# A change to a kernel

A Trainium2 kernel in raw Bass. Each change is traced through the code before it is run; then its result is given, and at the end why.

## The inputs

From the reference program:

~~~python
kernel_name = 'mk_flamingo_gated_d1_seqx_r4_b667d5'
~~~

The reference program's inputs, by name, type and shape:

~~~text
x: float32 [4, 512, 256]
ctx_1024: float32 [4, 1601, 256]
itok_BxS_0_511: int32 [4, 512]
g_xattn: float32 [1]
g_ffn: float32 [1]
L0_xattn_Wq: float32 [256, 256]
L0_xattn_Wkv: float32 [512, 256]
L0_xattn_Wo: float32 [256, 256]
L0_ffn_gate_w: float32 [8, 256]
L0_ffn_w1: float32 [8, 256, 1024]
L0_ffn_b1: float32 [8, 1024]
L0_ffn_w2: float32 [8, 1024, 256]
L0_ffn_b2: float32 [8, 256]
~~~

## The kernel

This version passes the check below. Parts that the changes do not touch are left out, as marked.

~~~python
from contextlib import ExitStack, nullcontext
import concourse.bass as bass
from concourse import mybir
P = 128
F32 = mybir.dt.float32
F16 = mybir.dt.float16
BF16 = mybir.dt.bfloat16
I32 = mybir.dt.int32
U8 = mybir.dt.uint8
U32 = mybir.dt.uint32
ALU = mybir.AluOpType
ACT = mybir.ActivationFunctionType
AX_X = mybir.AxisListType.X
HEADS, WIN, TOP_K = 16, 4, 2
EPS = 1e-5
MASKED = -3.0e38
X_SCALE, W_SCALE, H_SCALE = 64.0, 64.0, 4.0
W_UNSCALE = 1.0 / (H_SCALE * W_SCALE) / W_SCALE
def flamingo_layer(nc, x, ctx_in, seg, g_xattn, g_ffn, Wq, Wkv, Wo, gate_w, w1, b1, w2, b2, out):
    B, S, D = x.shape
    CTX = ctx_in.shape[1]
    E, _, F = w1.shape
    T = B * S // P
    TPB = S // P
    HD = D // HEADS
    KC = D // P
    FC = F // P
    NT = T * TOP_K + E - 1
    FULL = T * TOP_K
    N_TOK = B * S
    CHUNKS = CTX // P
    CTX_ROWS = CTX + WIN - 1
    SLOTS, HOME = 8, 4
    LATE = T - 4
    SEEN = T - 5
    UNITS = 4 * E
    UC = KC * F // 2
    assert TPB == 4 and KC == 2 and FC == 8 and T == 16 and UNITS == 2 * T and D == 256
    XD = D + E
    b2_split = nc.dram_tensor("b2_split", (2, E, D), F16).ap()
    xd = nc.dram_tensor("tokens_split", (N_TOK, XD), F32).ap()
    kv_near = [nc.dram_tensor(f"near_rows_{b}", (P, 2 * D), F32).ap() for b in range(B)]
    kv_all = nc.dram_tensor("all_rows", (B * CTX_ROWS, 2 * D), F32).ap()
# ... lines 44 to 53 left out
    with ExitStack() as ctx:
        def sb(name, shape, dt):
            return ctx.enter_context(nc.sbuf_tensor(name, shape, dt))
        def sem(name):
            return ctx.enter_context(nc.semaphore(name))
# ... lines 59 to 61 left out
        WT = sb("WT", [P, 2, KC, D], F32)
# ... lines 63 to 74 left out
        ident16 = sb("ident16", [P, P], F16)
# ... lines 76 to 139 left out
        def over(i, *dims, spare=spare):
            names = " ".join("abc"[:len(dims)])
            n = 1
            for d in dims:
                n *= d
            return spare[:, i:i + n].rearrange(f"p ({names}) -> p {names}", **dict(zip("abc", dims)))
# ... lines 146 to 197 left out
        xg16 = [g[:, 0:D].bitcast(F16) for g in xg]
        xT = [sel0_16[:, 2176 + 512 * i:2688 + 512 * i].rearrange("p (a c) -> p a c", a=4) for i in range(2)]
# ... lines 200 to 205 left out
        ps = ctx.enter_context(nc.psum_tensor("ps", [P, 8, 512], F32))
# ... lines 207 to 223 left out
        kv_bank = [ps[:, i, :] for i in (4, 5, 6, 7)]
        ps_x16 = ps[:, 0, :].bitcast(F16)
        ps_h = [ps[:, 1:3, :].rearrange("p a c -> p (a c)"), ps[:, 3:5, :].rearrange("p a c -> p (a c)")]
        ps_y = [ps[:, 5, :], ps[:, 6, :]]
        names = """unused x_in0 x_in1 x_in2 x_in3 seg_in wkv_in ctx_in0 ctx_in1 wraw_in small_in w_in0 w_in1 consts cast_consts
            seg_f seg_top_ok seg_top_ps segt_ps segt_ok seg_max_ok seg_flag win_ok
            wkvT_ps wkvT_ok0 wkvT_ok1 ctxT_ps ctxT_ok kv_ps kv_ok kv_out0 kv_out1 kv_out2 kv_out3
            wT_ps wT_ok small_ps small_T gates_t b2_in b2_hi_ok b2_lo_ok b2_rows_in b2_split_out
            g_ctx g_ctxT_ps g_ctxT g_kv_ps g_kv g_stored
            stats1 aggr1 var1 rstd1_ok shift1_ok xn_ok xnT_ps xnT_ok q_ps sel_in0 sel_in1 sel_in2 sel_in3 sel_in4 sel_in5 sel_in6 sel_in7
            kprod scored masked topped shifted exped summed inverted prob_ok v_ok v_ok_dve aT_ps aT_ok o_ps
            x1_ok stats2 aggr2 var2_ok rstd2_ok shift2_ok x2_ok x2_last x2hi_ok xsplit_ok xd_out0 xd_out1 xd_out2 x2T_ps x2T_ok logit_ps logit_ok
            w_hi_ok w_lo_ok out_in
            rt shifts_ok rt_exp comb_ok rt_ps b2_zeroed row_ps row_ok pad_hot_ok pad_ps pad_ok span_ps span_ok from_ps from_ok prev_ok tables list_ps tile_ps tile_ok prev_ps comb_in
            slot_w_ok gathered0 gathered1 gathered2 gathered3 xT_ps xT_ok h_ps silu_ok hhi_ok hlo_ok y_half y_ps y_low_ok y_ok scattered out_done""".split()
        s = {n: sem(n) for n in names}
        block = ctx.enter_context(nc.Block())
        def wait(eng, name, value):
            if not isinstance(value, int) or value > 0:
                eng.wait_ge(s[name], value)
        def slot(u):
            c = u % SLOTS
            if c < HOME:
                return sel[:, c, :, :]
            spot = 16 + 2 * (c - HOME)
            return w_parts[:, spot:spot + 2, :, :].rearrange("p u a c -> p (u a c)").bitcast(F32)\
                .rearrange("p (j c) -> p j c", j=WIN)
        def tiles_in(t, *lags):
            return [0 <= t + lag < T for lag in lags]
        def expert_steps(step, lead, lag):
            for q in range(-lead, NT + lag):
                step(q, q % 4, lambda d: 0 <= q + d < NT)
        def turned_at(u):
            return ps_x2T[:, 0:256] if u < LATE else ps[:, 2 * (u % 2), 0:256]
        def logits_at(u):
            return ps_logit[:, 0:E] if u < LATE or u % 2 else ps[:, 1, 0:E]
        def x2T_at(u):
            return x2T[:, :, :] if u < LATE else late_x2T[:, u % 2, :, :]
        def split_at(u):
            return xsplit[:, u % 3, :] if u < T - 3 else late_split[:, u - T + 3, :]
        def norm_call(u):
            return u // 2 if u < LATE else u - LATE // 2
        def inverse(some):
            return r_rs[:, some].rearrange("p (t o) -> p t o", o=1).to_broadcast([P, some.stop - some.start, E])
        def tile_count(eng):
            return eng.value_load(tiles_i[0:1, 0:1], min_val=FULL, max_val=NT)
        def filled(eng, tiles, q):
            return eng.If(tiles > q) if q >= FULL else nullcontext()
        def at(v):
            return slice(v, v + 1) if isinstance(v, int) else bass.ds(v, 1)
        def spread_mid(ap, n):
            return ap.rearrange("p (o c) -> p o c", o=1).to_broadcast([P, n, ap.shape[1]])
        def place(v):
            return w_parts[:, at(v), :, :].rearrange("p u a c -> p (u a c)").bitcast(F32)
        def part(v, a):
            return w_parts[:, at(v), a, :].rearrange("p u c -> p (u c)")
        def unit_places(eng, places, u):
            rank, j = u // 4, u % 4
            if j == 0:
                places[:] = [eng.value_load(order_i[0:1, r:r + 1], min_val=1, max_val=E) if r else 0
                             for r in (rank, rank + 1)]
            before_, own = places
            return own * 4 + (j - 2), before_ * 4 + j if j < 2 else own * 4 + (j - 4)
        def flag(eng):
            eng.wait_ge(s["seg_flag"], 1)
            return eng.value_load(general_i[0:1, 0:1], min_val=0, max_val=1)
        def weights_in(eng, t):
            e, k = t // 2, t % 2
            rows = (w1_rows, w2_rows)[k]
            n = (D, F)[k]
            dst = w_parts[:, 2 * t + 2:2 * t + 4, :, :].rearrange("p u a c -> p (u a c)").bitcast(F32)\
                .rearrange("p (k n) -> p k n", k=n // P)
            eng.dma_start(dst, rows[e * n:e * n + n, :].rearrange("(k p) n -> p k n", p=P)).then_inc(s[f"w_in{k}"], 16)
        @block.sync
        def _(sp):
# ... lines 299 to 303 left out
            def tokens_in(b):
                sp.dma_start(xs[:, TPB * b:TPB * b + TPB, :], x_v[:, TPB * b:TPB * b + TPB, :]).then_inc(s[f"x_in{b}"], 16)
            sp.wait_ge(s["wkv_in"], 16)
            tokens_in(2)
            def chunk(n, done, src, dst):
                sp.dma_start(ctx_g, ctx_rows[bass.ds(src, P), :]).then_inc(s["g_ctx"], 16)
                sp.wait_ge(s["g_kv"], n + 1)
                sp.dma_start(kv_all[bass.ds(dst, P), :], kv_g).then_inc(s["g_stored"], 16)
                wait(sp, "g_stored", done * 16 + 16)
                sp.sem_inc(s["unused"], 1)
# ... lines 314 to 354 left out
                    sp.wait_ge(s["aT_ps"], t - 1)
                    weights_in(sp, t - 7)
            for t in range(T + 2):
                step(t)
            sp.wait_ge(s["comb_ok"], 3)
            sp.dma_start(xd_comb[:, SEEN:T, :], r_comb[:, SEEN:T, :]).then_inc(s["comb_in"], 16)
            sp.wait_ge(s["b2_zeroed"], 1)
            sp.wait_ge(s["b2_split_out"], 32)
            sp.dma_start(b2_rows[0:2, :], b2_split.rearrange("i e n -> i (e n)")).then_inc(s["b2_rows_in"], 16)
            for n in range(3):
                sp.wait_ge(s[f"xd_out{n}"], 16 * ((T - n + 2) // 3))
            sp.wait_ge(s["comb_in"], 32)
            sp.wait_ge(s["out_in"], 16 * T)
            sp.wait_ge(s["rt"], RT_LIST)
            tiles = tile_count(sp)
            wait(sp, "scattered", tiles * 16)
            sp.sem_inc(s["unused"], 1)
        @block.gpsimd
        def _(pool):
            pool.memset(ident[:, :], 0.0).then_inc(s["consts"], 1)
            pool.memset(not_ahead[:, :], 0.0).then_inc(s["consts"], 1)
            pool.memset(ones16[:, :], 1.0).then_inc(s["consts"], 1)
            pool.memset(half[:, :], -0.5).then_inc(s["consts"], 1)
            pool.memset(sixteen[:, :], 16.0).then_inc(s["consts"], 1)
# ... lines 379 to 393 left out
            def first_norms(n, some):
                pool.wait_ge(s["aggr1"], some.stop)
                pool.tensor_scalar(rstd1[:, some], mv1[:, some, 1], EPS, None, ALU.add).then_inc(s["var1"], 1)
                pool.wait_ge(s["var1"], 2 * n - 1)
                pool.tensor_tensor(rstd1[:, some], rstd1[:, some], half[:, some], ALU.pow).then_inc(s["rstd1_ok"], 1)
                pool.wait_ge(s["rstd1_ok"], n)
                pool.tensor_tensor(shift1[:, some], mv1[:, some, 0], rstd1[:, some], ALU.mult).then_inc(s["var1"], 1)
                pool.wait_ge(s["var1"], 2 * n)
                pool.tensor_scalar(shift1[:, some], shift1[:, some], -1.0, None, ALU.mult).then_inc(s["shift1_ok"], 1)
# ... lines 403 to 407 left out
            def values(u):
                pool.wait_ge(s["prob_ok"], u + 1)
                v = slot(u)[:, :, D:2 * D].rearrange("p j (h d) -> p j h d", d=HD)
                pr = prob[:, u % 2, :, :].rearrange("p j (h o) -> p j h o", o=1).to_broadcast([P, WIN, HEADS, HD])
                pool.tensor_tensor(v, v, pr, ALU.mult).then_inc(s["v_ok"], 1)
# ... lines 413 to 442 left out
            def remainder(u):
                pool.wait_ge(s["x2hi_ok"], u + 1)
                pool.tensor_tensor(split_at(u)[:, D:2 * D], x2[:, u % 2, :], split_at(u)[:, 0:D], ALU.subtract)\
                    .then_inc(s["xsplit_ok"], 1)
            def shifts(some, found):
                pool.wait_ge(s["rt"], found)
                first = r_m8[:, some, 0:1].to_broadcast([P, some.stop - some.start, E])
                pool.tensor_tensor(r_tmp[:, some, :], logit[:, some, :], first, ALU.subtract).then_inc(s["shifts_ok"], 1)
# ... lines 451 to 482 left out
            pool.wait_ge(s["rt_exp"], 2)
            pool.wait_ge(s["rt"], RT_CUM)
            late = slice(SEEN, T)
            pool.tensor_scalar(r_p[:, late, :], r_ex[:, late, :], gate2[:, 0:1], None, ALU.mult).then_inc(s["comb_ok"], 1)
            pool.wait_ge(s["comb_ok"], 1)
            pool.tensor_tensor(r_p[:, late, :], r_p[:, late, :], r_m16[:, late, :], ALU.mult).then_inc(s["comb_ok"], 1)
            pool.wait_ge(s["rt"], RT_INVERSE)
            pool.wait_ge(s["comb_ok"], 2)
            pool.tensor_tensor(r_comb[:, late, :], r_p[:, late, :], inverse(late), ALU.mult).then_inc(s["comb_ok"], 1)
# ... lines 492 to 495 left out
            pool.wait_ge(s["comb_in"], 32)
            pool.wait_ge(s["rt"], RT_SLOT)
            tiles = []
            def moe(q, k, live):
                if live(1):
                    if q == -1:
                        pool.wait_ge(s["rt"], RT_LIST)
                        tiles.append(tile_count(pool))
                    with filled(pool, tiles[0] if tiles else None, q + 1):
                        e = pool.value_load(tile_e[0:1, at(q + 1)], min_val=0, max_val=E - 1)
                        pool.wait_ge(s["xT_ps"], q + 2)
                        pool.tensor_tensor(slot_w[:, at(q + 1)], xg[(k + 1) % 4][:, bass.ds(e + D, 1)], valid[:, at(q + 1)],
                                           ALU.mult).then_inc(s["slot_w_ok"], 1)
                if live(4):
                    with filled(pool, tiles[0] if tiles else None, q + 4):
                        wait(pool, "slot_w_ok", q + 1)
                        pool.indirect_dma_start(xg[k], None, xd, bass.IndirectOffsetOnAxis(slot_row[:, at(q + 4)], 0))\
                            .then_inc(s[f"gathered{k}"], 16)
                if live(-1):
                    if q == 1:
                        pool.wait_ge(s["out_in"], 16 * T)
                    with filled(pool, tiles[0] if tiles else None, q - 1):
                        wait(pool, "scattered", q * 16 - 16)
                        pool.wait_ge(s["y_ok"], q)
                        pool.indirect_dma_start(out_rows, bass.IndirectOffsetOnAxis(slot_row[:, at(q - 1)], 0),
                                                y_sb[(k + 3) % 4], None, compute_op=ALU.add).then_inc(s["scattered"], 16)
            expert_steps(moe, 4, 1)
            wait(pool, "scattered", tiles[0] * 16)
            pool.sem_inc(s["unused"], 1)
        @block.scalar
        def _(act):
# ... lines 527 to 542 left out
            def chunk(n):
                act.wait_ge(s["g_ctxT_ps"], n + 1)
                act.activation(ctxT_g.rearrange("p k c -> p (k c)"), ps[:, 6, 0:256], ACT.Copy).then_inc(s["g_ctxT"], 1)
                act.wait_ge(s["g_kv_ps"], n + 1)
                act.activation(kv_g, ps[:, 5, :], ACT.Copy).then_inc(s["g_kv"], 1)
# ... lines 548 to 550 left out
            def keys_values(b):
                act.wait_ge(s["kv_ps"], b + 1)
                act.activation(kv_sb[:, b, :], kv_bank[b], ACT.Copy).then_inc(s["kv_ok"], 1)
            keys_values(0)
            def first_x(u):
                act.wait_ge(s["shift1_ok"], 1 if u < TPB else 2)
                wait(act, "xnT_ps", u - 1)
                act.activation(xn[:, u % 2, :], xs[:, u, :], ACT.Identity, scale=rstd1[:, u:u + 1],
                               bias=shift1[:, u:u + 1]).then_inc(s["xn_ok"], 1)
            def first_turned(u):
                act.wait_ge(s["xnT_ps"], u + 1)
                wait(act, "q_ps", u)
                act.activation(xnT[:, :, :].rearrange("p k c -> p (k c)"), ps_t[:, 0:256], ACT.Copy)\
                    .then_inc(s["xnT_ok"], 1)
            def exponentials(t):
                act.wait_ge(s["shifted"], t + 1)
                act.activation(weight[t % 2].rearrange("p j h -> p (j h)"),
                               score[t % 2].rearrange("p j h -> p (j h)"), ACT.Exp,
                               scale=float(HD) ** -0.5).then_inc(s["exped"], 1)
            def attended(u):
                act.wait_ge(s["aT_ps"], u + 1)
                wait(act, "o_ps", u)
                act.activation(aT[:, :, :].rearrange("p k c -> p (k c)"), ps_a[:, 0:256], ACT.Copy)\
                    .then_inc(s["aT_ok"], 1)
            def second_x(u):
                n, c = u % 2, u % 4
                act.wait_ge(s["shift2_ok"], norm_call(u) + 1)
                wait(act, "x2T_ps", u - 1)
                wait(act, "xsplit_ok", u - 1)
                act.activation(x2[:, n, :], xs[:, u, :], ACT.Identity, scale=rstd2[:, c:c + 1],
                               bias=shift2[:, c:c + 1]).then_inc(s["x2_ok"], 1)
            def first_half(u):
                if u < T - 1:
                    act.wait_ge(s["x2_ok"], u + 1)
                else:
                    act.wait_ge(s["x2_last"], 1)
                if u < T - 3:
                    wait(act, f"xd_out{u % 3}", 16 * (u // 3))
                act.activation(split_at(u)[:, 0:D], x2[:, u % 2, :], ACT.Copy).then_inc(s["x2hi_ok"], 1)
            def token_out(u):
                act.wait_ge(s["xsplit_ok"], u + 1)
                act.dma_start(xd_v[u][:, 0:D], split_at(u).bitcast(F32)).then_inc(s[f"xd_out{u % 3}"], 16)
            def second_turned(u):
                act.wait_ge(s["x2T_ps"], u + 1)
                wait(act, "logit_ps", u if u < LATE else u - 1)
                act.activation(x2T_at(u).rearrange("p k c -> p (k c)"), turned_at(u), ACT.Copy).then_inc(s["x2T_ok"], 1)
            def logits_kept(u):
                act.wait_ge(s["logit_ps"], u + 1)
                act.activation(logit[:, u, :], logits_at(u), ACT.Copy, scale=1.0 / X_SCALE).then_inc(s["logit_ok"], 1)
            def exponentials_of(some, n):
                act.wait_ge(s["shifts_ok"], n)
                act.activation(r_ex[:, some, :], r_tmp[:, some, :], ACT.Exp).then_inc(s["rt_exp"], 1)
# ... lines 603 to 674 left out
            token_out(T - 1)
            act.wait_ge(s["rt"], RT_COMB)
            act.dma_start(xd_comb[:, 0:SEEN, :], r_comb[:, 0:SEEN, :]).then_inc(s["comb_in"], 16)
            exponentials_of(slice(SEEN, T), 2)
# ... lines 679 to 695 left out
            def split_weights(u):
                raw, to = unit_places(act, places, u)
                wait(act, "w_lo_ok", u - 1)
                act.activation(part(to, 0), place(raw), ACT.Copy, scale=W_SCALE).then_inc(s["w_hi_ok"], 1)
            act.wait_ge(s["rt"], RT_ORDER)
            for k in range(2):
                act.wait_ge(s[f"w_in{k}"], 16 * E)
            for u in range(2):
                split_weights(u)
            act.wait_ge(s["xT_ps"], 1)
            act.activation(xT[0].rearrange("p a c -> p (a c)"), ps_x16[:, 0:512], ACT.Copy).then_inc(s["xT_ok"], 1)
            def moe(q, k, live):
                if live(0):
                    n = k % 2
                    with filled(act, tiles, q):
                        e = act.value_load(tile_e[0:1, at(q)], min_val=0, max_val=E - 1)
                        biases = b1T[:, bass.ds(e * FC, FC)]
                        for c in range(FC):
                            if c % 4 == 0:
                                act.wait_ge(s["h_ps"], q * 2 + (c // 4 + 1))
                                wait(act, "hlo_ok", q * 2 - 4 + (c // 4 + 1))
                            act.activation(h32[n][:, c * P:c * P + P], ps_h[n][:, c * P:c * P + P], ACT.Silu,
                                           bias=biases[:, c:c + 1], scale=1.0 / (X_SCALE * W_SCALE))\
                                .then_inc(s["silu_ok"], 1)
                if q < UNITS - 4:
                    split_weights(q + 4)
                if q == 0:
                    act.wait_ge(s["from_ps"], 1)
                    act.activation(e_from[:, :], ps_from[0:E, 0:1], ACT.Copy).then_inc(s["from_ok"], 1)
                    act.wait_ge(s["from_ok"], 1)
                    act.activation(e_prev[:, :], ones16[0:E, :], ACT.Copy, scale=e_from[:, 0:1]).then_inc(s["prev_ok"], 1)
            act.wait_ge(s["rt"], RT_LIST)
            tiles = tile_count(act)
            expert_steps(moe, 2, 0)
        @block.tensor
        def _(pe):
            def spin(n, bank=5):
                for _ in range(n):
                    pe.matmul(ps[:, bank, 0:P], ones16[:, :], ones16[:, :], start=True, stop=True)
# ... lines 735 to 741 left out
            def context_turn(b, bank, first):
                for c in range(KC):
                    mm = pe.transpose(ps[:, bank, first + c * P:first + c * P + P], ctx0[:, b, c * P:c * P + P], ident[:, :])
                return mm
# ... lines 746 to 754 left out
            def keys_values(b):
                pe.wait_ge(s["ctxT_ok"], (b + 1) // 2 + 1)
                for c in range(KC):
                    mm = pe.matmul(kv_bank[b], ctxT[:, b, c, :], WkvT[:, c, :], start=(c == 0), stop=(c == KC - 1))
                mm.then_inc(s["kv_ps"], 1)
# ... lines 760 to 763 left out
            def chunk(n):
                pe.wait_ge(s["g_ctx"], n * 16 + 16)
                for c in range(KC):
                    mm = pe.transpose(ps[:, 6, P * c:P * c + P], ctx_g[:, c * P:c * P + P], ident[:, :])
                mm.then_inc(s["g_ctxT_ps"], 1)
                pe.wait_ge(s["g_ctxT"], n + 1)
                for c in range(KC):
                    mm = pe.matmul(ps[:, 5, :], ctxT_g[:, c, :], WkvT[:, c, :], start=(c == 0), stop=(c == KC - 1))
                mm.then_inc(s["g_kv_ps"], 1)
# ... lines 773 to 783 left out
            def query(u):
                if u == 0:
                    pe.wait_ge(s["wT_ok"], 1)
                pe.wait_ge(s["xnT_ok"], u + 1)
                wait(pe, "kprod", u - 1)
                for c in range(KC):
                    mm = pe.matmul(ps_q[u % 2][:, 0:D], xnT[:, c, :], WqT[:, c, :], start=(c == 0), stop=(c == KC - 1))
                mm.then_inc(s["q_ps"], 1)
            def first_turn(u):
                pe.wait_ge(s["xn_ok"], u + 1)
                wait(pe, "xnT_ok", u)
                for c in range(KC):
                    mm = pe.transpose(ps_t[:, c * P:c * P + P], xn[:, u % 2, c * P:c * P + P], ident[:, :])
                mm.then_inc(s["xnT_ps"], 1)
            def values(u):
                wait(pe, "aT_ok", u)
                for c in range(KC):
                    if u < T - 1:
                        pe.wait_ge(s["v_ok"], u + 1)
                    else:
                        pe.wait_ge(s["v_ok_dve"], c + 1)
                    for j in range(WIN):
                        mm = pe.matmul(ps_a[:, c * P:c * P + P], slot(u)[:, j, D + c * P:D + c * P + P],
                                       ident[:, :], start=(j == 0), stop=(j == WIN - 1))
                mm.then_inc(s["aT_ps"], 1)
            def outputs(u):
                pe.wait_ge(s["aT_ok"], u + 1)
                wait(pe, "x1_ok", u)
                for c in range(KC):
                    mm = pe.matmul(ps_o[:, 0:D], aT[:, c, :], WoT[:, c, :], start=(c == 0), stop=(c == KC - 1))
                mm.then_inc(s["o_ps"], 1)
# ... lines 815 to 830 left out
            def logits(u):
                pe.wait_ge(s["x2T_ok"], u + 1)
                if u == LATE:
                    pe.wait_ge(s["kprod"], T - 1)
                elif u > LATE:
                    pe.wait_ge(s["logit_ok"], u - 1)
                for c in range(KC):
                    mm = pe.matmul(logits_at(u), x2T_at(u)[:, c, :], gateT[:, c, :], start=(c == 0), stop=(c == KC - 1))
                mm.then_inc(s["logit_ps"], 1)
# ... lines 840 to 891 left out
            spin(36)
            pe.wait_ge(s["rt"], RT_CUM)
            last = r_cum[:, :, T - 1:T].rearrange("p e o -> p (e o)")
            pe.matmul(ps_members, ones16[:, :], last, start=True, stop=True).then_inc(s["rt_ps"], 1)
            pe.matmul(ps_row, ones16[:, :], last, start=True, stop=False)
            pe.matmul(ps_row, far_ahead[:, :], r_m16[:, 0, :], start=False, stop=False)
            pe.matmul(ps_row, ident16[:, :], row16[:, :], start=False, stop=True).then_inc(s["row_ps"], 1)
            pe.matmul(ps_base, not_ahead[:, :], r_m16[:, :, :], start=True, stop=False)
            pe.matmul(ps_base, ones16[:, :], r_cum[:, :, :].rearrange("p e t -> p t e"), start=False, stop=True)\
                .then_inc(s["rt_ps"], 1)
            spin(48)
            pe.wait_ge(s["rt"], RT_FIRST)
            pe.matmul(ps_span[0:E, 0:1], r_first[0:1, :], ident[0:1, 0:1], start=True, stop=True)
            pe.matmul(ps_span[0:E, 1:2], r_first[0:1, :], ident[0:1, 0:1], start=True, stop=False)
            pe.matmul(ps_span[0:E, 1:2], r_tf[0:1, :], ident[0:1, 0:1], start=False, stop=True).then_inc(s["span_ps"], 1)
            def rows_into_list(first, last):
                for n in range(first, last):
                    mm = pe.matmul(ps_list[:, 1:NT + 1], row_hot[:, n // 2, :, n % 2], col_tok[:, n // 2, :, n % 2],
                                   start=(n == 0), stop=(n == 2 * T - 1))
                return mm
# ... lines 912 to 916 left out
            spin(8)
            pe.wait_ge(s["rt"], RT_ROWS)
            rows_into_list(0, 8)
            spin(4)
            pe.wait_ge(s["rt"], RT_ROWS + 1)
            rows_into_list(8, 16)
            pe.wait_ge(s["tables"], TABLES)
            pe.matmul(ps_tile[:, NT:2 * NT], e_row[:, :], e_own[:, :], start=True, stop=True)
            pe.matmul(ps_tile[:, 2 * NT:3 * NT], ones16[0:E, :], e_new[:, :], start=True, stop=True)
            pe.wait_ge(s["pad_ok"], 1)
            pe.matmul(ps_tile[:, 0:NT], e_pad[:, :], e_new[:, :], start=True, stop=True).then_inc(s["tile_ps"], 1)
            pe.wait_ge(s["rt"], RT_ROWS + 2)
            rows_into_list(16, 24)
            spin(2)
            pe.wait_ge(s["rt"], RT_ROWS + 3)
            rows_into_list(24, 2 * T).then_inc(s["list_ps"], 1)
            spin(72)
            pe.wait_ge(s["rt"], RT_LIST)
            tiles = tile_count(pe)
            before_of = [pe.alloc_register(f"before_{n}") for n in range(8 + NT - FULL - 4)]
            expert_of = [pe.alloc_register(f"expert_{n}") for n in range(8 + NT - FULL - 4)]
            w_bytes = w_parts[:, :, :, :].rearrange("p u a c -> p (u a c)").bitcast(U8)
            def block_byte(register, top):
                return pe.snap(pe.snap(register, min_val=0, max_val=top) * (4 * 2 * UC * 2))
            def weights_at(first, unit, part, column, n):
                return w_bytes[:, bass.ds(first + (((unit * 2 + part) * UC + column) * 2), n * 2)].bitcast(F16)
            def up_chunk(q, n, c, first):
                products = []
                for kc in range(KC):
                    hi = weights_at(first, kc, 0, c * P, P)
                    lo = weights_at(first, kc, 1, c * P, P)
                    products += [(hi, xT[n][:, kc, :]), (hi, xT[n][:, KC + kc, :]), (lo, xT[n][:, kc, :])]
                for i, (w, xx) in enumerate(products):
                    mm = pe.matmul(ps_h[n][:, c * P:c * P + P], w, xx, start=(i == 0), stop=(i == len(products) - 1))
                if c % 4 == 3:
                    mm.then_inc(s["h_ps"], 1)
            def down_chunk(q, n, c, first, e):
                both = weights_at(first, KC + c // 4, 0, c % 4 * D, 2 * UC).rearrange("p (a c) -> p a c", a=2)[:, :, 0:D]
                rhi = weights_at(first, KC + c // 4, 0, c % 4 * D, D)
                hi, lo = h_hi[n][:, c * P:c * P + P], h_lo[n][:, c * P:c * P + P]
                sides = ps_y[n].rearrange("p (a c) -> p a c", a=2)
                if c < FC - 1:
                    pe.matmul(sides, hi, both, start=(c == 0), stop=False)
                    if c == 0:
                        pe.matmul(ps_y[n][:, 0:D], sixteen[:, :], b2_of(e), start=False, stop=False)
                    mm = pe.matmul(ps_y[n][:, 0:D], lo, rhi, start=False, stop=False)
                    if c == FC // 2 - 1:
                        mm.then_inc(s["y_half"], 1)
                else:
                    pe.matmul(ps_y[n][:, 0:D], lo, rhi, start=False, stop=False)
                    pe.matmul(sides, hi, both, start=False, stop=True).then_inc(s["y_ps"], 1)
            def turn(q):
                pe.wait_ge(s[f"gathered{q % 4}"], 16 * (q // 4 + 1))
                for h in range(4):
                    mm = pe.transpose(ps_x16[:, h * P:h * P + P], xg16[q % 4][:, h * P:h * P + P], ident16[:, :])
                mm.then_inc(s["xT_ps"], 1)
            b2_bytes = b2_rows[:, :].bitcast(U8)
            def b2_of(register):
                return b2_bytes[:, bass.ds(pe.snap(pe.snap(register, min_val=0, max_val=E - 1) * (D * 2)), D * 2)]\
                    .bitcast(F16)
            first_place = []
            def register(t):
                return t % 8 if t < FULL + 4 else 8 + t - FULL - 4
            def registers_for(t):
                n, some = register(t), slice(t, min(t + 4, NT))
                count = some.stop - some.start
                pe.reg_load(before_of[n:n + count], tile_p[0:1, some])
                pe.reg_load(expert_of[n:n + count], tile_e[0:1, some])
            def moe(q, k, live):
                n = (k + 1) % 2
                if q == -2:
                    registers_for(0)
                    first_place.append(block_byte(before_of[0], E))
                if q == 0:
                    pe.wait_ge(s["rt"], RT_PREV)
                    pe.matmul(ps_from[0:E, 0:1], r_prev[0:1, :], ident[0:1, 0:1], start=True, stop=True)\
                        .then_inc(s["from_ps"], 1)
                if q == 2:
                    pe.wait_ge(s["prev_ok"], 1)
                    pe.matmul(ps_prev[:, 0:NT], e_prev[:, :], e_own[:, :], start=True, stop=True)\
                        .then_inc(s["prev_ps"], 1)
                if q == 1:
                    pe.wait_ge(s["b2_rows_in"], 16)
                if k == 3 and q < FULL - 4:
                    pe.wait_ge(s["w_lo_ok"], q + 3)
                if k == 1 and 0 < q < FULL:
                    pe.wait_ge(s["w_lo_ok"], q + 3)
                up, down = before_of[register(min(q + 1, NT - 1))], expert_of[register(max(q - 1, 0))]
                if q + 1 >= FULL:
                    with filled(pe, tiles, q - 1):
                        first = block_byte(down, E - 1)
                        pe.wait_ge(s["hlo_ok"], q * 2)
                        for c in range(FC):
                            down_chunk(q - 1, n, c, first, down)
                    if live(2):
                        with filled(pe, tiles, q + 2):
                            pe.wait_ge(s["xT_ok"], q + 2)
                            turn(q + 2)
                    if live(1):
                        with filled(pe, tiles, q + 1):
                            first = block_byte(up, E)
                            pe.wait_ge(s["xT_ok"], q + 2)
                            for c in range(FC):
                                up_chunk(q + 1, n, c, first)
                else:
                    if q == -1:
                        spin(6)
                    if live(1):
                        up_first = first_place[0] if q == -1 else block_byte(up, E)
                        pe.wait_ge(s["xT_ok"], q + 2)
                    if live(-1):
                        down_first = block_byte(down, E - 1)
                    for c in range(FC):
                        if c % 4 == 0:
                            wait(pe, "hlo_ok", q * 2 - 1 + c // 4)
                        if live(1):
                            up_chunk(q + 1, n, c, up_first)
                        if live(-1):
                            down_chunk(q - 1, n, c, down_first, down)
                        if live(2) and c == TURN_AT:
                            with filled(pe, tiles, q + 2):
                                turn(q + 2)
                if k == 2 and q + 2 < FULL + 4:
                    if q == 2:
                        pe.wait_ge(s["rt"], RT_PLACES)
                    registers_for(q + 2)
                if q == FULL - 4:
                    registers_for(FULL + 4)
            expert_steps(moe, 2, 1)
        @block.vector
        def _(dve):
            v = nc.vector
            dve.wait_ge(s["consts"], 11)
            v.tensor_copy(ident16[:, :], ident[:, :]).then_inc(s["cast_consts"], 1)
            v.tensor_copy(iota[:, :], iota_i[:, :]).then_inc(s["cast_consts"], 1)
            v.tensor_copy(tok_f[:, :], tok_i[:, :]).then_inc(s["cast_consts"], 1)
# ... lines 1053 to 1088 left out
            def first_norm(b):
                dve.wait_ge(s[f"x_in{b}"], 16)
                for t in range(TPB * b, TPB * b + TPB):
                    v.bn_stats(st1[:, t, :], xs[:, t, :]).then_inc(s["stats1"], 1)
                for t in range(TPB * b, TPB * b + TPB):
                    dve.wait_ge(s["stats1"], t + 1)
                    v.bn_aggr(mv1[:, t, :], st1[:, t, :]).then_inc(s["aggr1"], 1)
# ... lines 1096 to 1135 left out
            def residual(u):
                if u == 0:
                    dve.wait_ge(s["gates_t"], 1)
                dve.wait_ge(s["o_ps"], u + 1)
                row = xs[:, u, :]
                v.scalar_tensor_tensor(out=row, in0=ps_o[:, 0:D], scalar=tanh_g[:, 0:1], in1=row,
                                       op0=ALU.mult, op1=ALU.add).then_inc(s["x1_ok"], 1)
                dve.wait_ge(s["x1_ok"], u + 1)
                v.bn_stats(st2[:, :], row).then_inc(s["stats2"], 1)
            def second_moments(u):
                dve.wait_ge(s["stats2"], u + 1)
                wait(dve, "shift2_ok", norm_call(u - 4) + 1 if u >= 4 else 0)
                v.bn_aggr(mv2[:, u % 4, :], st2[:, :]).then_inc(s["aggr2"], 1)
            for t in range(T):
# ... lines 1150 to 1160 left out
            def link(ins):
                done[0] += 1
                ins.then_inc(s["rt"], 1)
                dve.wait_ge(s["rt"], done[0])
            def by_expert(ap):
                return ap.rearrange("p (t o) -> p t o", o=1).to_broadcast([P, ap.shape[1], E])
            experts = iota[:, 0:E]
            def top_two(some):
                dve.wait_ge(s["logit_ok"], some.stop)
                for t in range(some.start, some.stop):
                    ins = v.max(r_m8[:, t, :], logit[:, t, :])
                link(ins)
                for t in range(some.start, some.stop):
                    ins = v.max_index(r_i8[:, t, :], r_m8[:, t, :], logit[:, t, :])
                link(ins)
            def chosen(some):
                n = some.stop - some.start
                found = r_i8[:, some, 0:2].rearrange("p t (a o) -> p a t o", o=1).to_broadcast([P, 2, n, E])
                numbers = experts.rearrange("p (a t e) -> p a t e", a=1, t=1).to_broadcast([P, 2, n, E])
                link(v.tensor_tensor(r_oh[:, :, some, :], found, numbers, ALU.is_equal))
                link(v.tensor_tensor(r_m16[:, some, :], r_oh[:, 0, some, :], r_oh[:, 1, some, :], ALU.add))
            def last_x():
                dve.wait_ge(s["rstd2_ok"], norm_call(T - 1) + 1)
                dve.wait_ge(s["x2T_ps"], T - 2)
                dve.wait_ge(s["x2hi_ok"], T - 2)
                dve.wait_ge(s["xsplit_ok"], T - 2)
                c = (T - 1) % 4
                v.tensor_scalar(x2[:, 1, :], xs[:, T - 1, :], mv2[:, c:c + 1, 0], rstd2[:, c:c + 1], ALU.subtract, ALU.mult)\
                    .then_inc(s["x2_last"], 1)
# ... lines 1190 to 1243 left out
            def count(ins):
                done[0] += 1
                ins.then_inc(s["rt"], 1)
            def spread_pairs(ap, n):
                return ap.rearrange("p (n o i) -> p n o i", o=1, i=2).to_broadcast([P, ap.shape[1] // 2, n, 2])
            def over_pairs(n, width):
                return twice[:, 0:width, :].rearrange("p (o r) i -> p o r i", o=1).to_broadcast([P, n, width, 2])
# ... lines 1251 to 1254 left out
            for h in range(2):
                dve.wait_ge(s["rt"], RT_HOT + 1 + h)
                count(v.tensor_tensor(col_tok[:, halves_of[h], :, :], col_tok[:, halves_of[h], :, :],
                                      spread_pairs(tok16[:, :], NT), ALU.mult))
# ... lines 1259 to 1290 left out
            link(v.tensor_copy(tile_e[:, :], l_tile[:, NT:2 * NT]))
            assert done[0] == RT_LIST
            def experts_above():
                link(v.tensor_scalar(r_key[:, :], r_rank[:, :], -1.0, None, ALU.add))
                above = r_key[:, :].rearrange("p (e o) -> p e o", o=1).to_broadcast([P, E, E])
                link(v.tensor_tensor(r_by[:, :, :], spread_mid(r_rank[:, :], E), above, ALU.is_equal))
                link(v.tensor_tensor(r_by[:, :, :], r_by[:, :, :], spread_mid(iota[:, 1:E + 1], E), ALU.mult))
                link(v.tensor_reduce(r_prev[:, :], r_by[:, :, :], AX_X, ALU.add))
                assert done[0] == RT_PREV
            places = []
            def split_weights(u):
                raw, to = unit_places(dve, places, u)
                dve.wait_ge(s["w_hi_ok"], u + 1)
                v.scalar_tensor_tensor(out=part(to, 1), in0=place(raw), scalar=W_SCALE, in1=part(to, 0),
                                       op0=ALU.mult, op1=ALU.subtract).then_inc(s["w_lo_ok"], 1)
            for u in range(2):
                split_weights(u)
            tiles = tile_count(dve)
            def halves(q, n, h):
                cols = slice(512 * h, 512 * h + 512)
                dve.wait_ge(s["silu_ok"], q * FC + 4 * (h + 1))
                wait(dve, "y_ps" if h else "y_half", q - 1)
                v.tensor_scalar(h_hi[n][:, cols], h32[n][:, cols], H_SCALE, None, ALU.mult).then_inc(s["hhi_ok"], 1)
                dve.wait_ge(s["hhi_ok"], q * 2 + (h + 1))
                v.scalar_tensor_tensor(out=h_lo[n][:, cols], in0=h32[n][:, cols], scalar=H_SCALE,
                                       in1=h_hi[n][:, cols], op0=ALU.mult, op1=ALU.subtract).then_inc(s["hlo_ok"], 1)
            def moe(q, k, live):
                n, m = k % 2, (k + 1) % 2
                if live(2) and 0 < q + 2 and q + 1 < FULL:
                    tokens_in_place(q, n)
                if q == -2:
                    experts_above()
                if q == 2:
                    dve.wait_ge(s["prev_ps"], 1)
                    link(v.tensor_copy(tile_p[:, 4:NT], ps_prev[:, 4:NT]))
                    assert done[0] == RT_PLACES
                if live(0):
                    with filled(dve, tiles, q):
                        halves(q, n, 1)
                if q < UNITS - 4:
                    split_weights(q + 4)
                if q + 1 >= FULL:
                    if live(-1):
                        rows_out(q, k, m)
                    if live(2):
                        tokens_in_place(q, n)
                if live(1):
                    with filled(dve, tiles, q + 1):
                        halves(q + 1, m, 0)
                if q + 1 < FULL and live(-1):
                    rows_out(q, k, m)
            def tokens_in_place(q, n):
                with filled(dve, tiles, q + 2):
                    dve.wait_ge(s["xT_ps"], q + 3)
                    wait(dve, "h_ps", q * 2 + 2)
                    v.tensor_copy(xT[n].rearrange("p a c -> p (a c)"), ps_x16[:, 0:512]).then_inc(s["xT_ok"], 1)
            def rows_out(q, k, m):
                with filled(dve, tiles, q - 1):
                    dve.wait_ge(s["y_ps"], q)
                    dve.wait_ge(s["slot_w_ok"], q)
                    wait(dve, "scattered", q * 16 - 64)
                    v.tensor_scalar(y_low[m], ps_y[m][:, D:2 * D], slot_w[:, at(q - 1)], None, ALU.mult)\
                        .then_inc(s["y_low_ok"], 1)
                    wait(dve, "y_low_ok", q)
                    v.scalar_tensor_tensor(out=y_sb[(k + 3) % 4], in0=ps_y[m][:, 0:D], scalar=slot_w[:, at(q - 1)],
                                           in1=y_low[m], op0=ALU.mult, op1=ALU.add).then_inc(s["y_ok"], 1)
            expert_steps(moe, 2, 1)
RT_SEEN, RT_COMB = 2, 8
RT_TOP, RT_CUM, RT_INVERSE, RT_FIRST, RT_HOT, RT_ROWS, RT_ORDER = 10, 13, 15, 22, 27, 32, 38
RT_SLOT, RT_LIST, RT_PREV, RT_PLACES = 42, 45, 49, 50
TURN_AT = 2
TABLES = 3
_INS = ["x", "ctx_1024", "itok_BxS_0_511", "g_xattn", "g_ffn", "L0_xattn_Wq", "L0_xattn_Wkv", "L0_xattn_Wo",
        "L0_ffn_gate_w", "L0_ffn_w1", "L0_ffn_b1", "L0_ffn_w2", "L0_ffn_b2"]
def kernel(**inputs):
    import numpy as _np
    import concourse.bacc as _bacc
    from concourse import mybir as _mybir
    from concourse.bass_utils import run_bass_kernel_spmd as _run
    nc = _bacc.Bacc("TRN2", target_bir_lowering=False, num_devices=1)
    arrays, args = {}, []
    for name in _INS:
        a = _np.ascontiguousarray(inputs[name])
        arrays[f"in_{name}"] = a
        args.append(nc.dram_tensor(f"in_{name}", a.shape, _mybir.dt.from_np(a.dtype), kind="ExternalInput").ap())
    shape = inputs["x"].shape
    args.append(nc.dram_tensor("out_0", shape, _mybir.dt.float32, kind="ExternalOutput").ap())
# ... lines 1378 to 1381 left out
~~~

## The check

Each version is built for the chip and then run in the instruction-level simulator with its race detector on. The run must end, and the outputs must be finite and agree with the reference within bounds. A version can fail by a data race, a semaphore race, a deadlock, NaN or inf, wrong values, a read of memory that it has not written, or a refusal by the build. The simulator fills memory that was never written with NaN and refuses most reads of bytes that still belong to an earlier tile.

## Change 1, to the kernel above

~~~diff
--- before.py
+++ after.py
@@ -235,7 +235,7 @@
             x1_ok stats2 aggr2 var2_ok rstd2_ok shift2_ok x2_ok x2_last x2hi_ok xsplit_ok xd_out0 xd_out1 xd_out2 x2T_ps x2T_ok logit_ps logit_ok
             w_hi_ok w_lo_ok out_in
             rt shifts_ok rt_exp comb_ok rt_ps b2_zeroed row_ps row_ok pad_hot_ok pad_ps pad_ok span_ps span_ok from_ps from_ok prev_ok tables list_ps tile_ps tile_ok prev_ps comb_in
-            slot_w_ok gathered0 gathered1 gathered2 gathered3 xT_ps xT_ok h_ps silu_ok hhi_ok hlo_ok y_half y_ps y_low_ok y_ok scattered out_done""".split()
+            slot_w_ok gathered0 gathered1 gathered2 gathered3 xT_ps xT_ok xT_in0 xT_in1 h_ps silu_ok hhi_ok hlo_ok y_half y_ps y_low_ok y_ok scattered out_done""".split()
         s = {n: sem(n) for n in names}
         block = ctx.enter_context(nc.Block())
         def wait(eng, name, value):
@@ -269,6 +269,11 @@
             return eng.value_load(tiles_i[0:1, 0:1], min_val=FULL, max_val=NT)
         def filled(eng, tiles, q):
             return eng.If(tiles > q) if q >= FULL else nullcontext()
+        def turned(eng, q):
+            if q == 0:
+                eng.wait_ge(s["xT_ok"], 1)
+            else:
+                eng.wait_ge(s[f"xT_in{q % 2}"], (q + 1) // 2 * 16)
         def at(v):
             return slice(v, v + 1) if isinstance(v, int) else bass.ds(v, 1)
         def spread_mid(ap, n):
@@ -361,12 +366,19 @@
             sp.wait_ge(s["b2_zeroed"], 1)
             sp.wait_ge(s["b2_split_out"], 32)
             sp.dma_start(b2_rows[0:2, :], b2_split.rearrange("i e n -> i (e n)")).then_inc(s["b2_rows_in"], 16)
+            sp.wait_ge(s["rt"], RT_LIST)
+            tiles = tile_count(sp)
+            def tokens_turned(q):
+                with filled(sp, tiles, q):
+                    sp.wait_ge(s[f"gathered{q % 4}"], 16 * (q // 4 + 1))
+                    wait(sp, "h_ps", q * 2 - 2)
+                    sp.dma_start(xT[q % 2], xg16[q % 4], transpose=True).then_inc(s[f"xT_in{q % 2}"], 16)
+            for q in range(1, NT):
+                tokens_turned(q)
             for n in range(3):
                 sp.wait_ge(s[f"xd_out{n}"], 16 * ((T - n + 2) // 3))
             sp.wait_ge(s["comb_in"], 32)
             sp.wait_ge(s["out_in"], 16 * T)
-            sp.wait_ge(s["rt"], RT_LIST)
-            tiles = tile_count(sp)
             wait(sp, "scattered", tiles * 16)
             sp.sem_inc(s["unused"], 1)
         @block.gpsimd
@@ -503,7 +515,7 @@
                         tiles.append(tile_count(pool))
                     with filled(pool, tiles[0] if tiles else None, q + 1):
                         e = pool.value_load(tile_e[0:1, at(q + 1)], min_val=0, max_val=E - 1)
-                        pool.wait_ge(s["xT_ps"], q + 2)
+                        turned(pool, q + 1)
                         pool.tensor_tensor(slot_w[:, at(q + 1)], xg[(k + 1) % 4][:, bass.ds(e + D, 1)], valid[:, at(q + 1)],
                                            ALU.mult).then_inc(s["slot_w_ok"], 1)
                 if live(4):
@@ -965,10 +977,10 @@
                 else:
                     pe.matmul(ps_y[n][:, 0:D], lo, rhi, start=False, stop=False)
                     pe.matmul(sides, hi, both, start=False, stop=True).then_inc(s["y_ps"], 1)
-            def turn(q):
-                pe.wait_ge(s[f"gathered{q % 4}"], 16 * (q // 4 + 1))
+            def first_tokens():
+                pe.wait_ge(s["gathered0"], 16)
                 for h in range(4):
-                    mm = pe.transpose(ps_x16[:, h * P:h * P + P], xg16[q % 4][:, h * P:h * P + P], ident16[:, :])
+                    mm = pe.transpose(ps_x16[:, h * P:h * P + P], xg16[0][:, h * P:h * P + P], ident16[:, :])
                 mm.then_inc(s["xT_ps"], 1)
             b2_bytes = b2_rows[:, :].bitcast(U8)
             def b2_of(register):
@@ -987,6 +999,7 @@
                 if q == -2:
                     registers_for(0)
                     first_place.append(block_byte(before_of[0], E))
+                    first_tokens()
                 if q == 0:
                     pe.wait_ge(s["rt"], RT_PREV)
                     pe.matmul(ps_from[0:E, 0:1], r_prev[0:1, :], ident[0:1, 0:1], start=True, stop=True)\
@@ -1006,16 +1019,13 @@
                     with filled(pe, tiles, q - 1):
                         first = block_byte(down, E - 1)
                         pe.wait_ge(s["hlo_ok"], q * 2)
+                        wait(pe, "y_ok", q - 2)
                         for c in range(FC):
                             down_chunk(q - 1, n, c, first, down)
-                    if live(2):
-                        with filled(pe, tiles, q + 2):
-                            pe.wait_ge(s["xT_ok"], q + 2)
-                            turn(q + 2)
                     if live(1):
                         with filled(pe, tiles, q + 1):
                             first = block_byte(up, E)
-                            pe.wait_ge(s["xT_ok"], q + 2)
+                            turned(pe, q + 1)
                             for c in range(FC):
                                 up_chunk(q + 1, n, c, first)
                 else:
@@ -1023,9 +1033,10 @@
                         spin(6)
                     if live(1):
                         up_first = first_place[0] if q == -1 else block_byte(up, E)
-                        pe.wait_ge(s["xT_ok"], q + 2)
+                        turned(pe, q + 1)
                     if live(-1):
                         down_first = block_byte(down, E - 1)
+                        wait(pe, "y_ok", q - 2)
                     for c in range(FC):
                         if c % 4 == 0:
                             wait(pe, "hlo_ok", q * 2 - 1 + c // 4)
@@ -1033,9 +1044,6 @@
                             up_chunk(q + 1, n, c, up_first)
                         if live(-1):
                             down_chunk(q - 1, n, c, down_first, down)
-                        if live(2) and c == TURN_AT:
-                            with filled(pe, tiles, q + 2):
-                                turn(q + 2)
                 if k == 2 and q + 2 < FULL + 4:
                     if q == 2:
                         pe.wait_ge(s["rt"], RT_PLACES)
@@ -1316,8 +1324,6 @@
                                        in1=h_hi[n][:, cols], op0=ALU.mult, op1=ALU.subtract).then_inc(s["hlo_ok"], 1)
             def moe(q, k, live):
                 n, m = k % 2, (k + 1) % 2
-                if live(2) and 0 < q + 2 and q + 1 < FULL:
-                    tokens_in_place(q, n)
                 if q == -2:
                     experts_above()
                 if q == 2:
@@ -1332,18 +1338,11 @@
                 if q + 1 >= FULL:
                     if live(-1):
                         rows_out(q, k, m)
-                    if live(2):
-                        tokens_in_place(q, n)
                 if live(1):
                     with filled(dve, tiles, q + 1):
                         halves(q + 1, m, 0)
                 if q + 1 < FULL and live(-1):
                     rows_out(q, k, m)
-            def tokens_in_place(q, n):
-                with filled(dve, tiles, q + 2):
-                    dve.wait_ge(s["xT_ps"], q + 3)
-                    wait(dve, "h_ps", q * 2 + 2)
-                    v.tensor_copy(xT[n].rearrange("p a c -> p (a c)"), ps_x16[:, 0:512]).then_inc(s["xT_ok"], 1)
             def rows_out(q, k, m):
                 with filled(dve, tiles, q - 1):
                     dve.wait_ge(s["y_ps"], q)
@@ -1358,7 +1357,6 @@
 RT_SEEN, RT_COMB = 2, 8
 RT_TOP, RT_CUM, RT_INVERSE, RT_FIRST, RT_HOT, RT_ROWS, RT_ORDER = 10, 13, 15, 22, 27, 32, 38
 RT_SLOT, RT_LIST, RT_PREV, RT_PLACES = 42, 45, 49, 50
-TURN_AT = 2
 TABLES = 3
 _INS = ["x", "ctx_1024", "itok_BxS_0_511", "g_xattn", "g_ffn", "L0_xattn_Wq", "L0_xattn_Wkv", "L0_xattn_Wo",
         "L0_ffn_gate_w", "L0_ffn_w1", "L0_ffn_b1", "L0_ffn_w2", "L0_ffn_b2"]
~~~

### Trace

1. Hunks in order.
 - `names`: `xT_in0`, `xT_in1` added.
 - `turned(eng, q)`: waits `xT_ok` >= 1 for tile 0, otherwise `xT_in{q%2}` >= `(q + 1) // 2 * 16`.
 - Sync: `RT_LIST` and `tile_count` move up; a loop over q = 1..NT-1 issues a transposing DMA from `xg16[q%4]` to `xT[q%2]`.
 - Pool: `slot_w` waits `turned(pool, q + 1)` instead of `xT_ps`.
 - PE: `turn` becomes `first_tokens` (tile 0 only, bank 0), called at q = -2; `wait(pe, "y_ok", q - 2)` appears before down chunks (banks 5, 6); `xT_ok` waits become `turned`; later turns go.
 - Vector: `tokens_in_place` and its calls go; `TURN_AT` goes.

2. Constants: UNITS = 4E = 2T = 32, so E = 8, FULL = 32, NT = 39, D = 256, XD = 264.

3. Is the transposing DMA legal? It is issued from Sync. The Trainium skill's DMA page ("DMA Transpose (X-bar)") wants HWDGE, an SBUF destination, 2-byte elements, partitions in multiples of 16, and 32-byte alignment. The source is `g[:, 0:D].bitcast(F16)`, [128, 512] F16. The destination is in SBUF, columns 2176 + 512i of `sel0_16`: byte offset 4352 = 136 x 32, plus 1024i. One `xg` row is 1056 = 33 x 32 bytes. The bases of `sel0_16` and `xg` are in lines left out. No printed term breaks a rule.

4. Does the layout match? The PE version gave `xT[p, h, c] = xg16[c, h*128 + p]`. A transpose of [128, 512] has 512 rows, row h*128 + p, and a [128, 4, 128] destination takes them in blocks of 128 partitions. That is the same mapping if the builder reads the 3-D destination blockwise. The Trainium skill does not say how it does. This stays the residual risk, for a refusal or for wrong values.

5. Is `xg` complete when the DMA reads it? `sp.wait_ge(s[f"gathered{q % 4}"], 16 * (q // 4 + 1))`: q = 1 needs gathered1 >= 16, q = 5 needs 32, q = 38 needs gathered2 >= 160, the tenth gather of that slot. These match tiles 2, 6, ..., 38.

6. Is `xT[q%2]` free? `wait(sp, "h_ps", q * 2 - 2)`. Up tile t gives two increments, so 2q-2 means tiles 0..q-2 are done, and tile q-2 was the last reader. q = 1 waits nothing, with `xT[1]` unused by tiles; older attention contents are over since `RT_LIST` follows routing of every token. q = 2 waits 2, so PE has read `xT[0]` as ACT left it. The TensorE page says matmuls complete in program order, so the increment on chunk 7 covers the earlier chunks.

7. Are the readers' counts right? q = 1: `xT_in1` >= 16. q = 2: `xT_in0` >= 16. q = 3: `xT_in1` >= 32. q = 31: 256, the sixteenth odd tile. q = 38: `xT_in0` >= 304, the nineteenth even tile after 0. All agree.

8. Can two DMAs on one semaphore be in flight, which the DMA page warns of? The q = 3 DMA waits `h_ps` >= 4, which needs up tile 1, which needed `xT_in1` >= 16. So the first 16 landed before the second DMA starts. Pool's wait for 16 may be passed late, but a partial later count cannot meet it early. Closed by the `h_ps` wait. Adjacent tiles use different semaphores.

9. Can two transposes in flight corrupt each other? The DMA page speaks of two streams; these all come from Sync, one stream, and the Pool DMAs printed are gathers and scatters without transpose.

10. Is `xg[k]` overwritten while Sync still reads it? The gather of tile q+4 at Pool step q follows `slot_w` of tile q in step q-1, which waited `turned(pool, q)`. At q = 4, the tile 8 gather follows `xT_in0` >= 32, so the tile 4 DMA has finished reading. For tile 0, `xT_ok` >= 1 comes from ACT after the PE transposes. `slot_w` reading `xg` is also behind its gather by the same chain.

11. What did the removed waits carry on `ps_y`? Down tile q-1 writes `ps_y[(q-1)%2]`, last read by `rows_out` for tile q-3. Its `y_ok` is number q-2, exactly `wait(pe, "y_ok", q - 2)`. q = 3 waits 1 (tile 0); q = 39 waits 37 inside `filled(pe, tiles, q - 1)`, so that tile exists. The earlier `y_low` read is ordered by the `y_low_ok` wait. Bank 5 or 6 is not shared then.

12. `ps_h`: up tile q+1 half 0 follows `hlo_ok` >= 2q-1, half 0 of tile q-1, whose Silu preceded it; half 1 waits 2q. In the tail, `hlo_ok` >= 2q comes first in a down block that runs whenever tile q+1 exists. Not dependent on the removed code.

13. Bank 0: `first_tokens` runs at q = -2, where `turn(0)` ran before, and increments `xT_ps` once. ACT's `xT_ps` >= 1 still holds and `xT_ok` reaches 1. The printed users of higher counts are all replaced; Vector's were deleted with their copies.

14. Can it hang? PE step q needs DMA q+1, which needs `h_ps` >= 2q (up tile q-1, PE step q-2) and gather q+1 (Pool step q-3). Pool step q-3 needs DMA q-2 and the scatter of tile q-4, whose `y_ok` q-3 comes from PE step q-3. All lie earlier. `y_ok` q-2 needs Vector step q-2, which needs up q-1 and down q-3 from PE step q-2, and `slot_w_ok` q-2 from Pool step q-4. No cycle. Sync's closing waits come after the loop, and `comb_in`, `b2_rows` are issued before it, so nothing of Sync's is held back.

15. The conditionals: every transpose, wait and turn with q >= 32 is under `tiles > q`, on Sync, PE and Pool alike, with `tiles` loaded after `RT_LIST`. Counts stay matched, since live tiles are contiguous.

16. Weights: the `w_lo_ok` waits at k = 3 and k = 1 are printed and untouched; q = -1 asks 2 units, q = 1 asks 4. They do not rest on `xT_ok`.

17. Weighing: ordering closes everywhere in print. The riskiest access is the transposing DMA into `xT[q%2]`, ordered by `wait(sp, "h_ps", q * 2 - 2)` against old readers and by `turned` for new ones. What remains open is the builder's treatment of the 3-D destination and the unseen alignment, first as a refusal, then as wrong values. The forecast is a pass with that reserve.

Verdict before the run: it passes the check (chance of passing: 62 in 100).

### Result

The version passed the check. It also gave the right result on a Trainium2 chip.

## Why change 1 passed

A near version failed with a data race:

~~~text
PsumBankConflict: PSUM bank conflict (core 0): PE WRITE(ps) and the earlier DVE READ(ps) both use PSUM bank 6, partitions 0-31, and nothing orders them: the earlier instruction is DVE instruction #348 and engine PE is only synchronized with DVE instructions through #346.
[cut]
~~~

From that version to this one:

~~~diff
--- before.py
+++ after.py
@@ -1020,4 +1020,5 @@
                         first = block_byte(down, E - 1)
                         pe.wait_ge(s["hlo_ok"], q * 2)
+                        wait(pe, "y_ok", q - 2)
                         for c in range(FC):
                             down_chunk(q - 1, n, c, first, down)
@@ -1036,4 +1037,5 @@
                     if live(-1):
                         down_first = block_byte(down, E - 1)
+                        wait(pe, "y_ok", q - 2)
                     for c in range(FC):
                         if c % 4 == 0:
~~~

The easiest place to break is `ps_y`. PE step q writes tile q-1 into the bank that Vector's `rows_out` last read for tile q-3. Before the change, `pe.wait_ge(s["xT_ok"], q + 2)` ordered this by the way: the Vector copy of tile q+1 stood at the start of Vector step q-1, behind `rows_out` of step q-2. The change deletes that copy.

In the main loop the wait left is `wait(pe, "hlo_ok", q * 2 - 1 + c // 4)`. At c = 0 it asks 2q-1, half 0 of tile q-1, done in Vector step q-2 by `halves(q + 1, m, 0)`, just ahead of `rows_out`. So from q = 4 on, chunks 0 to 3 could write while Vector still read tile q-3. At q = 3 the read is still ordered, because PE step 2 ends with the `RT_PLACES` wait and Vector signals that in its step 2, behind `rows_out` of step 1. The message fits: bank 6 is `ps_y[1]`, the bank that step q = 4 writes, and PE is synchronized through #346, likely the last half-0 instruction, while the read, #348, is likely in `rows_out`. `wait(pe, "y_ok", q - 2)` before the chunk loop closes it, since `y_ok` number q-2 belongs to tile q-3.

The tail waits `hlo_ok` 2q, half 1 in Vector step q-1, already behind that read, so its added wait repeats an order. The rule is from the message, and the PSUM page agrees: two engines on one bank and quadrant must be ordered.

The trace in hindsight. The forecast was right. Step 11 decided it: it matched `y_ok` q-2 to the read of tile q-3, though it did not work out that `hlo_ok` 2q-1 leaves that read open. Step 17 called the transposing DMA the riskiest access; the near version's fault was on `ps_y`. The result settles for this build the doubts of steps 3 and 4: the transpose was accepted, and the values came out right in the simulator and on the chip. Those steps rested on unseen bases of `xg` and `sel0_16` and on the builder's handling of the 3-D destination.

To carry over. When a copy on one engine is replaced by a DMA, list what the wait on that copy's semaphore also ordered through the engine's program order, and check each remaining PSUM bank reuse against the position of the last read.
